# A change to a kernel

A Trainium2 kernel in Tile. Each change is traced through the code before it is run; then its result is given, and at the end why.

## The inputs

From the reference program:

~~~python
kernel_name = 'mk_conv_attn_hybrid_d4_conv_nhwc96_6cbbf9'
~~~

The reference program's inputs, by name, type and shape:

~~~text
x: float32 [4, 64, 64, 96]
L0_conv_W_in: float32 [384, 96]
L0_conv_conv_w: float32 [192, 192, 3, 3]
L0_conv_conv_b: float32 [192]
L0_conv_x_proj_w: float32 [38, 192]
L0_conv_dt_proj_w: float32 [192, 6]
L0_conv_dt_proj_b: float32 [192]
L0_conv_A_logs: float32 [192, 16]
L0_conv_Ds: float32 [192]
L0_conv_W_out: float32 [96, 192]
L1_conv_dw_kernel: float32 [3, 3, 1, 96]
L1_conv_dw_bias: float32 [96]
L1_conv_pw_kernel: float32 [1, 1, 96, 96]
L1_conv_pw_bias: float32 [96]
L1_conv_gamma: float32 [96]
L1_conv_beta: float32 [96]
L1_conv_moving_mean: float32 [96]
L1_conv_moving_var: float32 [96]
L2_attn_Wqkv: float32 [96, 288]
L2_attn_bqkv: float32 [288]
L2_attn_Wff: float32 [96, 96]
L2_attn_bff: float32 [96]
L2_ffn_W1: float32 [384, 96]
L2_ffn_b1: float32 [384]
L2_ffn_W2: float32 [96, 384]
L2_ffn_b2: float32 [96]
L3_attn_w1: float32 [192, 96]
L3_attn_bn1_gamma: float32 [192]
L3_attn_bn1_beta: float32 [192]
L3_attn_bn1_mean: float32 [192]
L3_attn_bn1_var: float32 [192]
L3_attn_r: float32 [192, 192]
L3_attn_i: float32 [192, 192]
L3_attn_rb: float32 [192]
L3_attn_ib: float32 [192]
L3_attn_w2: float32 [96, 192]
L3_attn_bn2_gamma: float32 [96]
L3_attn_bn2_beta: float32 [96]
L3_attn_bn2_mean: float32 [96]
L3_attn_bn2_var: float32 [96]
L3_ffn_W1: float32 [384, 96]
L3_ffn_b1: float32 [384]
L3_ffn_W2: float32 [96, 384]
L3_ffn_b2: float32 [96]
~~~

## The kernel

This version passes the check below. Parts that the changes do not touch are left out, as marked.

~~~python
from contextlib import ExitStack
from itertools import chain
import numpy as np
import concourse.bass as bass
import concourse.tile as tile
from concourse import mybir
from concourse._compat import with_exitstack
F32 = mybir.dt.float32
F16 = mybir.dt.float16
F8 = mybir.dt.float8e5
AF = mybir.ActivationFunctionType
ALU = mybir.AluOpType
PSUM = bass.MemoryType.PSUM
DRAM = bass.MemoryType.DRAM
NB = 4
HW = 64
L = HW * HW
C = 96
DI = 192
NS = 16
NG = DI // 8
RK = 6
BLK = 512
NBLK = L // BLK
# ... lines 25 to 29 left out
def tap_window(ky, kx, r0):
    dy, dx = ky - 1, kx - 1
    ra, rb = max(0, -dy - r0), min(RPB, HW - dy - r0)
    ca, cb = max(0, -dx), min(HW, HW - dx)
    return dy, dx, ra, rb, ca, cb
CH = 1024
NCH = L // CH
NEXT = "next"
LONG = "long"
class Region:
    def __init__(self, tc):
        self.tc, self.stack = tc, ExitStack()
    def sbuf(self, name):
        return self.stack.enter_context(self.tc.tile_pool(name=name, bufs=1, reuse_waits="tile"))
    def psum(self, name):
        return self.stack.enter_context(
            self.tc.tile_pool(name=name, bufs=1, space=PSUM, reuse_waits="tile")
        )
    def close(self):
        self.stack.close()
@with_exitstack
def layers(ctx: ExitStack, tc: tile.TileContext, a: dict, out):
    nc = tc.nc
    ca = ctx.enter_context(tc.tile_pool(name="a_const", bufs=1))
    cb = ctx.enter_context(tc.tile_pool(name="b_const", bufs=1))
    dr = ctx.enter_context(tc.tile_pool(name="dram", bufs=1, space=DRAM))
    ordered = [False]
    def const(name, shape, src, pool=None):
# ... lines 58 to 69 stand in the diff
    d4 = const("d4", [C, 2], a["ds"])
    nega = const("nega", [128, NG], a["a_logs"])
    nc.vector.tensor_scalar(d4, d4, 4.0, None, ALU.mult)
    nc.scalar.activation(nega, nega, AF.Exp)
    nc.vector.tensor_scalar(nega, nega, -1.0, None, ALU.mult)
    num = ca.tile([128, 4], F32, tag="num", name="num")
    for k, v in enumerate((1.0, -1.0, 1e-5, 1.5)):
        nc.vector.memset(num[:, k : k + 1], v)
    def dram(name, shape):
        return [dr.tile(shape, F32, tag=f"{name}{b}", name=f"{name}{b}") for b in range(NB)]
    delta_s = [dram("delta_s", [DI, L]), dram("deltaT_s", [DI, L])]
    du_s = [dram("du_s", [DI, L]), dram("duT_s", [DI, L])]
    bc_s = [dram("bc_s", [2 * NS, L]), dram("bcT_s", [2 * NS, L])]
    y_s = [dram("y_s", [DI, L]), dram("yT_s", [DI, L])]
    y2_s = dram("y2_s", [DI, L])
    ud_s = dram("ud_s", [DI, L])
    sz_s = dram("sz_s", [DI, L])
    x1 = dram("x1", [C, L])
    z_s = dram("z_s", [128, 3, N1 * N1])
    def natural_exp():
        ins = nc.scalar.preload_act_table_set("natural_log_exp_and_others")
        if not ordered[0]:
            tc.keep_in_program_order(ins)
    late = []
    def store(dst, src):
        late.append((dst, src))
    def flush():
        for dst, src in late:
# ... lines 98 to 149 stand in the diff
    us, xps, xbs, szs = {}, {}, {}, {}
    def bank_taker(pool, n):
        free = list(range(n))
        def take(name, rows=C, cols=BLK, held=()):
            while not free:
                yield NEXT
                if held:
                    yield from settle(held)
            k = free.pop(0)
            t = pool.tile([128, BLK], F32, tag=f"bank{k}", name=name)
            return t[:rows, :cols], lambda: free.append(k)
        return take
    def settle(held):
        while held:
            cost, f, args = held.pop()
            yield cost
            f(*args)
# ... lines 167 to 218 stand in the diff
                nc.sync.dma_start(
                    xb[:, : hi - lo, :],
                    x[:, lo * HW : hi * HW].rearrange("p (r w) -> p r w", w=HW),
                )
                return xb
            nxt = load_x(0)
            for i in range(NBLK):
                yield from until(lambda: i - 2 < count("conv") and i - 2 < count("z"))
# ... lines 227 to 230 left out
                xb = xbs[b, i] = nxt
                nc.scalar.activation(
                    xb[:, :n, :], xb[:, :n, :], AF.Identity, scale=gn[:, 0:1], bias=gn[:, 1:2]
                )
                xp = xps[b, i] = wk.tile([C, 2, RPB + 2, HW], F32, tag="xp", name="xp", bufs=2)
                for c in range(2):
                    for ra, rb in ((0, 5), (5, n)):
                        p, give = yield from take("p_xp", C, (rb - ra) * HW)
                        yield (0.8, 0, 0, 0)
                        nc.tensor.matmul(
                            p, lhsT=w_in[:, c * C : (c + 1) * C], rhs=xb[:, ra:rb, :],
# ... lines 242 to 245 left out
                        nc.scalar.copy(xp[:, c, ra:rb, :], p.rearrange("p (r w) -> p r w", w=HW))
                        give()
                done["project", b] = i + 1
                if i + 1 < NBLK:
                    yield from until(lambda: i - 1 < count("z"))
                    yield (0, 0, 0, 0, 1)
# ... lines 252 to 262 stand in the diff
                    nc.tensor.matmul(
                        p, lhsT=w_in[:, DI + c * C : DI + (c + 1) * C],
                        rhs=xb[:, r0 - lo : r0 - lo + RPB, :], start=True, stop=True,
# ... lines 266 to 268 left out
                    nc.scalar.copy(sz[:, c, :], p)
                    give()
                done["z", b] = i + 1
        def convolve():
            for i in range(NBLK):
                yield from until(lambda: i < count("project"))
                r0, lo, hi = rows_of(i)
                xp = xps.pop((b, i))
                for oc in range(2):
                    p, give = yield from take("p_conv")
                    pr = p.rearrange("p (r w) -> p r w", w=HW)
                    todo = [(t, kc) for t in conv_taps() for kc in range(2)]
                    for k, ((ky, kx), kc) in enumerate(todo):
# ... lines 282 to 284 left out
                        at = r0 + dy - lo
                        nc.tensor.matmul(
                            pr[:, ra:rb, ca_:cb_],
                            lhsT=conv_w[:, kc, ky * 3 + kx, oc * C : (oc + 1) * C],
                            rhs=xp[:, kc, at + ra : at + rb, ca_ + dx : cb_ + dx],
# ... lines 290 to 297 stand in the diff
                    yield (0, 0.68, 0, 0)
                    nc.scalar.activation(
                        u[:, oc, :], p, AF.Identity, bias=conv_b[:, oc : oc + 1]
                    )
                    give()
                done["u", b] = i + 1
        def k2(name, rows=C):
            return wk.tile([rows, BLK], F32, tag=name, name=name, bufs=2 * deep)
        soft = []
        def gates():
            for i in range(NBLK):
                yield from until(lambda: i < count("u") and i < count("z"))
                cols = slice(i * BLK, (i + 1) * BLK)
                u = us[b, i]
                sz = szs.pop((b, i))
                yield LONG
                flush()
                nc.scalar.activation(u, u, AF.Silu)
                nc.scalar.activation(sz, sz, AF.Silu)
                natural_exp()
# ... lines 318 to 322 left out
                for c in range(2):
                    ud = k2("ud")
# ... lines 325 to 357 left out
        def scan_inputs():
            for k in range(2 * NBLK):
                yield from until(lambda: soft)
                i, c = k // 2, k % 2
                rows, cols = slice(c * C, (c + 1) * C), slice(i * BLK, (i + 1) * BLK)
                e, r, w, lg, u = soft.pop(0)
                yield (0, 0, 1.25, 0)
                flush()
                done["back", b] = k // 2
                nc.gpsimd.tensor_tensor(w, w, e, ALU.subtract)
                yield (0, 0, 1.25, 0)
                nc.gpsimd.tensor_tensor(r, r, lg, ALU.add)
                yield (0, 0, 1.25, 0)
                nc.gpsimd.tensor_tensor(r, r, w, ALU.subtract)
                store(delta_s[0][b][rows, cols], r)
                yield (0, 0, 1.25, 0, 1.6)
                flush()
                nc.gpsimd.tensor_tensor(u, r, u, ALU.mult)
                store(du_s[0][b][rows, cols], u)
                done["soft" + str(c), b] = i + 1
            yield NEXT
            flush()
# ... lines 380 to 394 stand in the diff
            nxt.append(load_terms(k))
        yield NEXT
        yield NEXT
        sums = {}
        used = set()
        def gate(k, p, give, sz):
            nc.vector.tensor_tensor(sz, p, sz, ALU.mult)
            give()
            sums[k] = sz
        def add_up():
            held = []
# ... lines 406 to 412 stand in the diff
                for j, x in enumerate(nxt.pop(0)):
                    nc.tensor.matmul(p, lhsT=ident[:C, :C], rhs=x, start=(j == 0), stop=(j == 2))
                yield from settle(held)
                held.append(((0, 0, 0, 0.7), gate, (k, p, give, sz)))
                yield NEXT
                if k + 1 + ahead < 2 * NBLK:
                    yield (0, 0, 0, 0, 2.4)
                    nxt.append(load_terms(k + 1 + ahead))
            yield from settle(held)
        yield ("beside", add_up())
# ... lines 423 to 430 stand in the diff
                if c == 0:
                    p, give = yield from take("p_out")
                yield (0.9, 0, 0, 0)
                y = sums.pop(2 * i + c)
                nc.tensor.matmul(p, lhsT=w_out[:, c, :], rhs=y, start=(c == 0), stop=(c == 1))
                used.add(2 * i + c)
            yield NEXT
            yield (0, 0, 0, 0.7)
            nc.vector.tensor_tensor(xr, p, xr, ALU.add)
            give()
            yield NEXT
# ... lines 442 to 454 stand in the diff
    setup = ExitStack()
    tmp = setup.enter_context(tc.tile_pool(name="b_setup", bufs=4))
    tps = setup.enter_context(tc.tile_pool(name="b_setup_psum", bufs=1, space=PSUM))
    def scratch(name, shape):
        return tmp.tile(shape, F32, tag="w_tmp", name=name)
    def rsqrt(t, eps):
        nc.vector.tensor_scalar(t, t, eps, None, ALU.add)
        nc.scalar.activation(t, t, AF.Sqrt)
        nc.vector.reciprocal(t, t)
    pw = const("pw", [C, C], a["pw"], cb)
    dw = const("dw", [C, 9], a["dw"], cb)
    l1v = const("l1v", [C, 6], a["l1v"], cb)
    taps = cb.tile([C, 9, C], F32, tag="taps", name="taps")
    for t in range(9):
        nc.vector.tensor_scalar(taps[:, t, :], pw, dw[:, t : t + 1], None, ALU.mult)
    l1s = cb.tile([C, 2], F32, tag="l1s", name="l1s")
    nc.vector.tensor_copy(l1s[:, 0:1], l1v[:, 5:6])
    rsqrt(l1s[:, 0:1], 1e-3)
    nc.vector.tensor_tensor(l1s[:, 0:1], l1s[:, 0:1], l1v[:, 2:3], ALU.mult)
# ... lines 474 to 495 left out
        for k, shape in (("b1", [128, 3]), ("b2", [C, 1])):
# ... lines 497 to 511 left out
    nc.vector.tensor_tensor(bn1["mean"], bn1["mean"], bn1["gamma"], ALU.mult)
# ... lines 513 to 539 left out
    def evacuate(dst, src, relu=False):
        flip[0] ^= 1
        if ordered[0] or flip[0]:
            nc.scalar.activation(dst, src, AF.Relu if relu else AF.Copy)
        elif relu:
            nc.vector.tensor_scalar(dst, src, 0.0, None, ALU.max)
        else:
            nc.vector.tensor_copy(dst, src)
    def add_to(dst, src):
        (nc.gpsimd if ordered[0] else nc.vector).tensor_tensor(dst, dst, src, ALU.add)
    def rest(b, take, deep):
        outer = Region(tc)
        t = outer.sbuf(f"t{b}").tile([C, L], F32, tag="t", name="t")
        ready = {}
        def count(stage):
            return ready.get(stage, 0)
        def layer1(wk):
            x3 = x1[b].rearrange("p (r w) -> p r w", w=HW)
            def load(i):
                r0, lo, hi = rows_of(i)
# ... lines 560 to 565 stand in the diff
            def finish(i, p, give):
                nc.scalar.activation(
                    t[:, blk(i)], p, AF.Identity, scale=l1s[:, 0:1], bias=l1s[:, 1:2]
                )
                give()
# ... lines 571 to 583 stand in the diff
                    nc.tensor.matmul(
                        p3[:, ra:rb, ca_:cb_], lhsT=taps[:, ky * 3 + kx, :],
                        rhs=x[:, at + ra : at + rb, ca_ + dx : cb_ + dx],
# ... lines 587 to 590 left out
                held.append(((0, 0.68, 0, 0), finish, (i, p, give)))
            yield NEXT
            yield from settle(held)
        def layernorm(wk, hold, dst, source, result, previous=None):
            def half_of(h):
                half = range(h * NBLK // 2, (h + 1) * NBLK // 2)
                yield from until(lambda: count(source) > half[0])
                yield from until(lambda: h == 0 or (result, "var", 0) in ready)
                pv, give_v = yield from take("p_var", 128)
                held, squares = [], []
                def variance():
                    i, sq = squares.pop(0)
                    at = 32 * (i - half[0])
# ... lines 604 to 612 left out
                for i in half:
                    yield from until(lambda: count(source) > i)
                    pm, give = yield from take("p_mean", C, held=held)
# ... lines 616 to 633 left out
                nc.scalar.activation(y, pv, AF.Ln, bias=num[:, 2:3])
# ... lines 635 to 638 left out
                nc.vector.scalar_tensor_tensor(w, pv, 1e-5, w, ALU.add, ALU.mult)
                give_v()
                ready[result, "var", h] = True
# ... lines 642 to 644 left out
                (nc.gpsimd if ordered[0] else nc.vector).tensor_tensor(y, y, w, ALU.mult)
                yield NEXT
                yield NEXT
                def scale(i, pr, give):
                    kept = {} if dst.dtype == F32 else {"saturate": False}
                    nc.vector.tensor_tensor(dst[:, blk(i)], hold[:, blk(i)], pr, ALU.mult, **kept)
                    give()
                    ready[result] = i + 1
                held = []
# ... lines 654 to 660 stand in the diff
                yield from settle(held)
            return [half_of(0), half_of(1)]
        def attention(wk, ln):
            yield from until(lambda: count("ln_a") > 0)
            pg, give_g = yield from take("p_gram", C + 1, C + 1)
            before = None
            def gram(i, lt):
                for j in range(4):
                    nc.tensor.matmul(
                        pg, lhsT=lt[:, j, :], rhs=lt[:, j, :],
                        start=(i == 0 and j == 0), stop=(i == NBLK - 1 and j == 3),
                    )
            for i in range(NBLK):
                yield from until(lambda: count("ln_a") > i)
# ... lines 675 to 677 left out
                for j in range(4):
                    at = i * BLK + j * 128
                    nc.tensor.transpose(pt[:, j, :], ln[:C, at : at + 128], ident[:C, :C])
# ... lines 681 to 691 left out
                return wk.tile([rows, cols], F32, tag="at", name=name, bufs=5)
            step = (0.5, 0.3, 0, 0)
# ... lines 694 to 724 left out
            def add(i, p, give):
# ... lines 726 to 739 left out
        def feed_forward(wk, weights, q, source, result, write=None):
# ... lines 741 to 743 left out
            def first():
                for i in range(NBLK):
# ... lines 746 to 754 left out
                    for j in range(3):
# ... lines 756 to 762 left out
                        held.append(((0, 1.2, 0, 0), out_of, (j, p, give)))
                    yield from settle(held)
                    yield (0, 0, 1.8, 0)
                    h = wk.tile([128, 3, BLK], F8, tag="h8", name="h8", bufs=2)
                    engine.tensor_copy(h, y, saturate=False)
                    hs[i] = h
            def second():
                for i in range(NBLK):
                    yield from until(lambda: i in hs)
# ... lines 772 to 774 left out
                    h = hs.pop(i)
                    for j in range(3):
                        nc.tensor.matmul(
                            p, lhsT=w2[:, j, :], rhs=h[:, j, :], start=(j == 0), stop=(j == 2)
                        )
# ... lines 780 to 786 stand in the diff
                    engine.tensor_tensor(t[:, blk(i)], t[:, blk(i)], z, ALU.add)
                    if write is not None:
                        write(i)
                    ready[result] = i + 1
                yield NEXT
                flush()
            return [second(), first()]
        def filter_in(wk, ln):
            ln3 = ln.rearrange("p (n1 n2) -> p n1 n2", n2=N1)
            def third(hc):
                hs = slice(hc * N1, (hc + 1) * N1)
                yield from until(lambda: count("hb") >= hc)
                hb = wk.tile([128, N1, N1], F32, tag="hb", name="hb")
                z = wk.tile([128, N1, N1], F32, tag="z", name="z")
                def gate(k, p, give):
                    nc.vector.scalar_tensor_tensor(
                        hb[:, 8 * k : 8 * k + 8, :], p, 0.0,
                        filt[:, hs].unsqueeze(1).broadcast_to([128, 8, N1]), ALU.max, ALU.mult,
# ... lines 805 to 849 left out
        def filter_mid(wk, os_):
            def load(k0):
                z = wk.tile([128, 3, 4, N1], F32, tag="zl", name="zl", bufs=3)
                nc.sync.dma_start(
                    z.rearrange("p h k c -> p h (k c)"), z_s[b][:, :, k0 * N1 : (k0 + 4) * N1]
                )
                tw = wk.tile([128, 4, 128], F32, tag="tw", name="tw", bufs=3)
                nc.sync.dma_start(tw, a["dft2"][:, k0 : k0 + 4, :])
                return z, tw
            nxt = [load(0), load(4)]
# ... lines 860 to 870 left out
            for k0 in range(0, N1 + 4, 4):
                if k0 < N1:
# ... lines 873 to 887 left out
                    for j in range(4):
                        at = N1 * (j % 2)
# ... lines 890 to 935 left out
        def filter_out(wk, vs):
            t3 = t.rearrange("p (n1 n2) -> p n2 n1", n2=N1)
            def load(n0):
                tw = wk.tile([128, 4, N1], F32, tag="itw", name="itw", bufs=3 * deep)
                nc.sync.dma_start(tw, a["idft2"][:, n0 : n0 + 4, :])
                return tw
            nxt = [load(0), load(4), load(8)]
            yield NEXT
            yield NEXT
            def add(n0, p, give):
# ... lines 946 to 971 left out
        wk = mid.sbuf(f"mid{b}")
# ... lines 973 to 981 left out
        inner = Region(tc)
        yield [filter_in(inner.sbuf(f"filter_in{b}"), ln)], [inner, normal]
        wide, inner = Region(tc), Region(tc)
        os_ = wide.sbuf(f"os{b}").tile([128, N1, C], F32, tag="os", name="os")
        yield [filter_mid(inner.sbuf(f"filter_mid{b}"), os_), shift()], [inner]
        vs = wide.sbuf(f"vs{b}").tile([128, N1, C], F32, tag="vs", name="vs")
        yield [filter_turn(os_, vs)], []
        inner = Region(tc)
        yield [filter_out(inner.sbuf(f"filter_out{b}"), vs)], [inner, wide]
        def write(i):
            store(out[:, b * L + i * BLK : b * L + (i + 1) * BLK], t[:, blk(i)])
        last = Region(tc)
        wk = last.sbuf(f"last{b}")
        hold = wk.tile([C, L], F32, tag="hold", name="hold")
        q8 = wk.tile([C, L], F8, tag="q8", name="q8")
        ready["t4"] = NBLK
        yield [
# ... lines 999 to 1037 stand in the diff
        return slice(q * CH, (q + 1) * CH)
    halves = [(b, o) for b in range(NB) for o in ((0, 1) if b < NB - 1 else (1, 0))]
    phases = [(b, g, o) for b, o in halves for g in range(NG)]
    N = len(phases)
    dls, Bs, Ss, reps, pys, yss = {}, {}, {}, {}, {}, {}
    def load_delta(n, q):
        if n < N:
            b, g, o = phases[n]
            t = dls[n, q] = big.tile([128, CH], F32, tag="dl", name="dl", bufs=5)
            nc.sync.dma_start(
                t, delta_s[o][b][g * 8 : g * 8 + 8, chunk(q)].unsqueeze(0).broadcast_to([NS, 8, CH])
            )
    def load_du(n, q):
        if n < N:
            b, g, o = phases[n]
            t = Bs[n, q] = big.tile([128, CH], F32, tag="B", name="B", bufs=8)
            nc.sync.dma_start(
                t, du_s[o][b][g * 8 : g * 8 + 8, chunk(q)].unsqueeze(0).broadcast_to([NS, 8, CH])
# ... lines 1056 to 1076 left out
    def reduce(n, half):
        if n < 0:
            return
        py = pys[n, half] = ps.tile([128, BLK], F32, tag="py", name="py")
        for j in range(4):
            q, k = 2 * half + j // 2, j % 2
            nc.tensor.matmul(
                py[32 * j : 32 * j + 32, :], lhsT=red, rhs=Ss[n, q][:, k * BLK : (k + 1) * BLK],
                start=True, stop=True,
            )
    def result(n, half):
        if n >= 0:
            ys = yss[n, half] = big.tile([128, BLK], F32, tag="ys", name="ys", bufs=2)
            nc.scalar.copy(ys, pys.pop((n, half)))
    def store_result(n, half):
        if n < 0:
            return
        b, g, o = phases[n]
        ys = yss.pop((n, half))
        for j in range(4):
            i = 4 * half + j
# ... lines 1098 to 1183 stand in the diff
        load_delta(0, q)
        times_b(0, q)
    for q in range(NCH):
        load_rep(0, 1, q)
        load_du(1, q)
    with tc.manual_schedule():
        ordered[0] = True
        pa = decay(0, 0)
        for n in range(N + 1):
            h = n // NG
            end = n == N
            for q in range(NCH):
# ... lines 1196 to 1199 left out
                if n % NG == 0 and 0 < n < N and q > 0:
                    load_rep(h, 1, q - 1)
# ... lines 1202 to 1212 stand in the diff
                if end:
                    continue
                s = Ss[n, q] = big.tile([128, CH], F32, tag="S", name="S", bufs=5)
                nc.vector.tensor_tensor_scan(
                    s, pa, Bs[n, q], Ss[n, q - 1][:, CH - 1 : CH] if q else 0.0, ALU.mult, ALU.add
                )
                if q < 3:
# ... lines 1220 to 1235 stand in the diff
                if k > 0:
                    load_du(n + 2, k - 1)
                if n % NG == NG - 2:
# ... lines 1239 to 1245 left out
                nc.vector.tensor_tensor_scan(
                    pa[:, ::-1], pa[:, ::-1], Bs[n, q][:, ::-1],
                    edge if k else 0.0, ALU.mult, ALU.add,
                )
                if k < 3:
                    edge = big.tile([128, 1], F32, tag="edge", name="edge", bufs=2)
                    nc.vector.tensor_copy(edge, pa[:, 0:1])
                nc.vector.tensor_tensor(Ss[n, q], Ss[n, q], pa, ALU.add)
                if k > 0:
                    times_c(n, q + 1)
                if k == 3:
# ... lines 1257 to 1272 stand in the diff
    f = lambda v: np.ascontiguousarray(v)
    cols = lambda v, n: f(v.reshape(n, -1).T)
    o = {}
    o["xT"] = f(i["x"].reshape(NB * L, C).T)
    o["w_inT"] = f(i["L0_conv_W_in"].T)
    w = i["L0_conv_conv_w"].reshape(DI, 2, C, 9)
    o["convT"] = f(w.transpose(2, 1, 3, 0))
    o["conv_b"] = cols(i["L0_conv_conv_b"], 2)
    o["xprojT"] = f(i["L0_conv_x_proj_w"].reshape(RK + 2 * NS, 2, C).transpose(2, 1, 0))
    o["dt_wT"] = f(i["L0_conv_dt_proj_w"].T)
    o["dt_b"] = cols(i["L0_conv_dt_proj_b"], 2)
    o["a_logs"] = f(i["L0_conv_A_logs"].reshape(NG, 8, NS).transpose(2, 1, 0).reshape(128, NG))
    o["ds"] = cols(i["L0_conv_Ds"], 2)
    o["w_outT"] = f(i["L0_conv_W_out"].reshape(C, 2, C).transpose(2, 1, 0))
    ch = np.arange(C) // 3
    o["gavg"] = (ch[:, None] == ch[None, :]).astype(np.float32) / np.float32(3)
    o["red"] = (np.arange(128)[:, None] % 8 == np.arange(32)[None, :]).astype(np.float32)
# ... lines 1290 to 1300 stand in the diff
    o["dw"] = f(i["L1_conv_dw_kernel"].reshape(9, C).T)
    o["l1v"] = f(
        np.stack(
# ... lines 1304 to 1308 left out
    o["wk_a"] = f(np.concatenate([w[:, C : 2 * C], v[None, C : 2 * C]]))
    o["wv_a"] = f(np.concatenate([w[:, 2 * C :], v[None, 2 * C :]]))
# ... lines 1311 to 1319 left out
    for k in ("gamma", "beta", "mean", "var"):
# ... lines 1321 to 1329 left out
    turn = lambda k: np.exp(2j * np.pi * (k % L) / L)
    def pairs(m, axis):
# ... lines 1332 to 1344 left out
def kernel(**inputs):
# ... lines 1346 to 1349 left out
    for name, v in host_layout({k: np.asarray(v) for k, v in inputs.items()}).items():
        arrays[f"in_{name}"] = v
        args[name] = nc.dram_tensor(
# ... lines 1353 to 1359 left out
~~~

## The check

Each version is built for the chip and then run in the instruction-level simulator with its race detector on. The run must end, and the outputs must be finite and agree with the reference within bounds. A version can fail by a data race, a semaphore race, a deadlock, NaN or inf, wrong values, a read of memory that it has not written, or a refusal by the build. The simulator fills memory that was never written with NaN and refuses most reads of bytes that still belong to an earlier tile. Tile gives a tile its slot at its first write; tiles of one tag take their slots in the order in which the code first writes them, while other ready work may be reordered; a deadlock over slots is found when the kernel is built.

## Change 1, to the kernel above

~~~diff
--- before.py
+++ after.py
@@ -58,12 +58,7 @@
         t = (pool or ca).tile(shape, F32, tag=name, name=name)
         nc.sync.dma_start(t, src)
         return t
-    gavg = const("gavg", [C, C], a["gavg"])
-    w_in = const("w_in", [C, 2 * DI], a["w_inT"])
-    conv_w = const("conv_w", [C, 2, 9, DI], a["convT"])
     conv_b = const("conv_b", [C, 2], a["conv_b"])
-    xproj = const("xproj", [C, 2, RK + 2 * NS], a["xprojT"])
-    dt_w = const("dt_w", [RK, DI], a["dt_wT"])
     dt_b = const("dt_b", [C, 2], a["dt_b"])
     w_out = const("w_out", [C, 2, C], a["w_outT"])
     red = const("red", [128, 32], a["red"])
@@ -98,52 +93,38 @@
             nc.sync.dma_start(dst, src)
         late.clear()
     done = {}
-    def turn(pool, pairs, roomy):
-        width = CH if roomy else CH // 4
+    def turn(side, pairs):
+        width = L // 16
         w = width // HW
-        def load(k):
-            src = pairs[k][0]
-            t = pool.tile([C, L], F32, tag="turn", name="turn", bufs=2 if roomy else 1)
-            nc.sync.dma_start(t[: src.shape[0], :], src)
-            return t
-        def copy(o, t, q):
-            nc.scalar.copy(
-                o.rearrange("p (w h) -> p w h", h=HW),
-                t.rearrange("p (h w) -> p w h", w=HW)[:, q * w : (q + 1) * w, :],
-            )
-        nxt = None
-        for k, (src, dst) in enumerate(pairs):
-            if nxt is None:
-                yield (0, 0, 0, 0, 6.3)
-                nxt = load(k)
-                for _ in range(5):
-                    yield NEXT
-            t, nxt = nxt, None
-            if roomy and k + 1 < len(pairs):
-                yield (0, 0, 0, 0, 6.3)
-                nxt = load(k + 1)
+        t = side[:, :L]
+        for src, dst in pairs:
             n = src.shape[0]
+            yield (0, 0, 0, 0, 6.3)
+            nc.sync.dma_start(t[:n, :], src)
+            for _ in range(5):
+                yield NEXT
             for q in range(L // width):
                 yield (0, 1.94 * width / CH, 0, 0, 6.3 * width / L)
+                o = side[:n, L + (q % 2) * width : L + (q % 2 + 1) * width]
+                nc.scalar.copy(
+                    o.rearrange("p (w h) -> p w h", h=HW),
+                    t[:n, :].rearrange("p (h w) -> p w h", w=HW)[:, q * w : (q + 1) * w, :],
+                )
+                store(dst[:, q * width : (q + 1) * width], o)
+                yield NEXT
                 flush()
-                o = pool.tile([C, width], F32, tag="turned", name="turned", bufs=3 if roomy else 2)
-                copy(o[:n, :], t[:n, :], q)
-                store(dst[:, q * width : (q + 1) * width], o[:n, :])
-                if not roomy:
-                    yield NEXT
-                    flush()
-                    yield NEXT
-        yield NEXT
-        flush()
     def halves_of(src, dst):
         return [(src[k * C : (k + 1) * C, :], dst[k * C : (k + 1) * C, :]) for k in range(2)]
-    def turns(pool, b, roomy):
+    def turns(side, b):
+        yield from until(lambda: done.get(("back", b), 0) == NBLK)
         pairs = [(bc_s[0][b], bc_s[1][b])]
         for s in (delta_s, du_s):
             pairs += halves_of(s[0][b], s[1][b])
-        yield from turn(pool, pairs, roomy)
-    def turn_back(pool, b, roomy):
-        yield from turn(pool, halves_of(y_s[1][b], y2_s[b]), roomy)
+        yield from turn(side, pairs)
+        done["turns", b] = True
+    def turn_back(side, b):
+        yield from until(lambda: ("columns", b) in done)
+        yield from turn(side, halves_of(y_s[1][b], y2_s[b]))
     def rows_of(i):
         r0 = RPB * i
         return r0, max(r0 - 1, 0), min(r0 + RPB + 1, HW)
@@ -167,52 +148,60 @@
     def until(ready):
         while not ready():
             yield NEXT
-    def before_scans(b, wk, take, deep=1, more=0, prev=None):
+    kept = []
+    norm = {}
+    def group_norm(wk, take, images, ready):
+        n = len(images)
+        mv = ca.tile([C, n, 2], F32, tag=f"mv{n}", name="mv")
+        held = []
+        yield from until(ready)
+        for k, b in enumerate(images):
+            stats = wk.tile([C, NBLK, 6], F32, tag="stats", name="stats", bufs=2)
+            for i in range(NBLK):
+                xs = wk.tile([C, BLK], F32, tag="xs", name="xs", bufs=4)
+                nc.sync.dma_start(xs, a["xT"][:, b * L + i * BLK : b * L + (i + 1) * BLK])
+                nc.vector.bn_stats(stats[:, i, :], xs)
+                if i % 2 == 1 and n > 1:
+                    yield NEXT
+            nc.vector.bn_aggr(mv[:, k, :], stats.rearrange("p a b -> p (a b)"))
+        gn, d = (ca.tile([C, k, n], F32, tag=f"gn{k}{n}", name="gn") for k in (2, 3))
+        mean, var, t = (d[:, k, :] for k in range(3))
+        gavg = kept[0]
+        pm, give = yield from take("pm", C, n)
+        nc.tensor.matmul(pm, lhsT=gavg, rhs=mv[:, :, 0], start=True, stop=True)
+        nc.vector.tensor_copy(mean, pm)
+        give()
+        nc.vector.tensor_tensor(t, mv[:, :, 0], mean, ALU.subtract)
+        nc.vector.tensor_tensor(t, t, t, ALU.mult)
+        nc.vector.tensor_tensor(t, t, mv[:, :, 1], ALU.add)
+        pv, give = yield from take("pv", C, n)
+        nc.tensor.matmul(pv, lhsT=gavg, rhs=t, start=True, stop=True)
+        nc.vector.tensor_scalar(var, pv, 1e-5, None, ALU.add)
+        give()
+        nc.scalar.activation(var, var, AF.Sqrt)
+        natural_exp()
+        nc.vector.reciprocal(gn[:, 0, :], var)
+        nc.vector.tensor_tensor(gn[:, 1, :], mean, gn[:, 0, :], ALU.mult)
+        nc.vector.tensor_scalar(gn[:, 1, :], gn[:, 1, :], -1.0, None, ALU.mult)
+        for k, b in enumerate(images):
+            norm[b] = gn[:, :, k]
+    def before_scans(b, wk, take, deep=1, prev=None):
         x = a["xT"][:, b * L : (b + 1) * L]
-        xs_tag = "xs" if more else "ud"
+        if prev is None:
+            kept[:] = [
+                const("gavg", [C, C], a["gavg"], wk),
+                const("w_in", [C, 2 * DI], a["w_inT"], wk),
+                const("conv_w", [C, 2, 9, DI], a["convT"], wk),
+                const("xproj", [C, 2, RK + 2 * NS], a["xprojT"], wk),
+                const("dt_w", [RK, DI], a["dt_wT"], wk),
+            ]
+        gavg, w_in, conv_w, xproj, dt_w = kept
         def count(stage):
             before = NBLK if prev is None else done[stage, prev]
             return done.get((stage, b), 0) + before - NBLK
         def project():
-            stats = wk.tile([C, NBLK, 6], F32, tag="stats", name="stats")
-            held = []
-            for i in range(NBLK + 2):
-                if i >= 2:
-                    yield (0, 0, 0, 0.7)
-                    nc.vector.bn_stats(stats[:, i - 2, :], held[i - 2])
-                else:
-                    yield NEXT
-                if i < NBLK:
-                    yield (0, 0, 0, 0, 0.8)
-                    held.append(wk.tile([C, BLK], F32, tag=xs_tag, name="xs", bufs=2 * deep))
-                    nc.sync.dma_start(held[i], x[:, i * BLK : (i + 1) * BLK])
-            mv = wk.tile([C, 2], F32, tag="mv", name="mv")
-            nc.vector.bn_aggr(mv, stats.rearrange("p a b -> p (a b)"))
-            gn = wk.tile([C, 4], F32, tag="gn", name="gn", bufs=2)
-            pm, give = yield from take("pm", C, 1)
-            nc.tensor.matmul(pm, lhsT=gavg, rhs=mv[:, 0:1], start=True, stop=True)
-            yield NEXT
-            yield (0.5, 0.3, 1, 0)
-            nc.scalar.copy(gn[:, 2:3], pm)
-            give()
-            nc.gpsimd.tensor_tensor(gn[:, 3:4], mv[:, 0:1], gn[:, 2:3], ALU.subtract)
-            nc.gpsimd.tensor_tensor(gn[:, 3:4], gn[:, 3:4], gn[:, 3:4], ALU.mult)
-            nc.gpsimd.tensor_tensor(gn[:, 3:4], gn[:, 3:4], mv[:, 1:2], ALU.add)
-            pv, give = yield from take("pv", C, 1)
-            nc.tensor.matmul(pv, lhsT=gavg, rhs=gn[:, 3:4], start=True, stop=True)
-            yield NEXT
-            yield (0, 0, 0, 0.2)
-            nc.vector.tensor_scalar(gn[:, 3:4], pv, 1e-5, None, ALU.add)
-            give()
-            yield NEXT
-            yield LONG
-            nc.scalar.activation(gn[:, 3:4], gn[:, 3:4], AF.Sqrt)
-            natural_exp()
-            yield NEXT
-            yield (0, 0, 1, 0.2)
-            nc.vector.reciprocal(gn[:, 0:1], gn[:, 3:4])
-            nc.gpsimd.tensor_tensor(gn[:, 1:2], gn[:, 2:3], gn[:, 0:1], ALU.mult)
-            nc.gpsimd.tensor_scalar(gn[:, 1:2], gn[:, 1:2], -1.0, None, ALU.mult)
+            yield from until(lambda: b in norm)
+            gn = norm[b]
             def load_x(i):
                 _, lo, hi = rows_of(i)
                 xb = wk.tile([C, RPB + 2, HW], F32, tag="xb", name="xb", bufs=2)
@@ -252,11 +241,11 @@
                     nxt = load_x(i + 1)
         def project_z():
             for i in range(NBLK):
-                yield from until(lambda: (b, i) in xbs and i - deep - more < count("gate"))
+                yield from until(lambda: (b, i) in xbs and i - deep < count("gate"))
                 yield NEXT
                 r0, lo, hi = rows_of(i)
                 xb = xbs.pop((b, i))
-                sz = szs[b, i] = wk.tile([C, 2, BLK], F32, tag="sz", name="sz", bufs=deep + more)
+                sz = szs[b, i] = wk.tile([C, 2, BLK], F32, tag="sz", name="sz", bufs=deep)
                 for c in range(2):
                     p, give = yield from take("p_z")
                     yield (1, 0, 0, 0)
@@ -290,8 +279,8 @@
                             start=(k == 0), stop=(k == len(todo) - 1),
                         )
                     if oc == 0:
-                        yield from until(lambda: i - 2 - more < count("back"))
-                        u = us[b, i] = wk.tile([C, 2, BLK], F32, tag="u", name="u", bufs=2 + more)
+                        yield from until(lambda: i - 2 < count("back"))
+                        u = us[b, i] = wk.tile([C, 2, BLK], F32, tag="u", name="u", bufs=2)
                     else:
                         done["conv", b] = i + 1
                     yield NEXT
@@ -380,15 +369,16 @@
             done["back", b] = NBLK
             yield NEXT
         return [scan_inputs(), gates(), convolve(), project_z(), project()]
-    def post(wk, take, b, ahead):
-        def load(name, src, k, bufs):
+    def post(place, take, b, ahead):
+        yield from until(lambda: ("scans", b) in done)
+        def load(name, src, k):
             i, c = divmod(k, 2)
-            t = wk.tile([C, BLK], F32, tag=name, name=name, bufs=bufs)
+            t = place(name, k)
             nc.sync.dma_start(t, src[b][c * C : (c + 1) * C, i * BLK : (i + 1) * BLK])
             return t
         def load_terms(k):
             terms = (("y_in", y_s[0]), ("u_in", ud_s), ("y2_in", y2_s))
-            return [load(name, src, k, 1 + ahead) for name, src in terms]
+            return [load(name, src, k) for name, src in terms]
         nxt = []
         for k in range(1 + ahead):
             yield (0, 0, 0, 0, 2.4)
@@ -406,7 +396,7 @@
             for k in range(2 * NBLK):
                 yield from until(lambda: k < 2 or k - 2 in used)
                 yield (0, 0, 0, 0, 0.8)
-                sz = load("sz_in", sz_s, k, 2)
+                sz = load("sz_in", sz_s, k)
                 p, give = yield from take("p_y", C, held=held)
                 yield (2.4, 0, 0, 0)
                 flush()
@@ -423,8 +413,7 @@
         for i in range(NBLK):
             cols = slice(i * BLK, (i + 1) * BLK)
             p = None
-            flush()
-            xr = wk.tile([C, BLK], F32, tag="xr", name="xr", bufs=ahead)
+            xr = place("xr", i)
             nc.sync.dma_start(xr, a["xT"][:, b * L + i * BLK : b * L + (i + 1) * BLK])
             for c in range(2):
                 yield from until(lambda: 2 * i + c in sums)
@@ -442,13 +431,13 @@
             yield (0, 0.63, 0, 0, 1.6)
             nc.scalar.activation(xr, xr, AF.Relu)
             store(x1[b][:, cols], xr)
-        yield NEXT
-        flush()
-        yield NEXT
+            yield NEXT
+            flush()
+            done["x1", b] = i + 1
     ident = const("ident", [128, 128], a["ident"], cb)
     mean_w = const("mean_w", [C, 32], a["mean_w"], cb)
     centre = const("centre", [C, C], a["centre"], cb)
-    pick = const("pick", [128, 4, C], a["pick"], cb)
+    pick = const("pick", [128, C], a["pick"], cb)
     head_mask = const("head_mask", [C, C], a["head_mask"], cb)
     dft1 = const("dft1", [128, 2, N1], a["dft1"], cb)
     idft1 = const("idft1", [128, 2, N1], a["idft1"], cb)
@@ -560,6 +549,9 @@
                 x = wk.tile([C, RPB + 2, HW], F32, tag="x", name="x", bufs=2)
                 nc.sync.dma_start(x[:, : hi - lo, :], x3[:, lo:hi, :])
                 return x
+            def arrived(i):
+                return done.get(("x1", b), 0) >= min(i + 2, NBLK)
+            yield from until(lambda: arrived(0))
             nxt = load(0)
             yield NEXT
             held = []
@@ -571,13 +563,17 @@
                 ready["t1"] = i + 1
             for i in range(NBLK):
                 r0, lo, hi = rows_of(i)
-                x = nxt
+                if nxt is None:
+                    yield from until(lambda: arrived(i))
+                    nxt = load(i)
+                    yield NEXT
+                x, nxt = nxt, None
                 p, give = yield from take("p_l1", C, held=held)
                 p3 = p.rearrange("p (r w) -> p r w", w=HW)
                 for k, (ky, kx) in enumerate(conv_taps()):
                     if k % 3 == 0:
                         yield (2.4, 0, 0, 0, 0 if k else 1)
-                        if k == 0 and i + 1 < NBLK:
+                        if nxt is None and i + 1 < NBLK and arrived(i + 1):
                             nxt = load(i + 1)
                     dy, dx, ra, rb, ca_, cb_ = tap_window(ky, kx, r0)
                     at = r0 + dy - lo
@@ -654,7 +650,8 @@
                 for i in half:
                     pr, give = yield from take("p_rstd", C, held=held)
                     yield (1, 0, 0, 0)
-                    nc.tensor.matmul(pr, lhsT=pick[:, i - half[0], :], rhs=y, start=True, stop=True)
+                    at = slice(32 * (i - half[0]), 32 * (i - half[0]) + 32)
+                    nc.tensor.matmul(pr, lhsT=pick[at, :], rhs=y[at, :], start=True, stop=True)
                     yield from settle(held)
                     held.append(((0, 0, 0, 0.7), scale, (i, pr, give)))
                 yield NEXT
@@ -780,7 +777,7 @@
                     yield NEXT
                     yield (0, 1.1, 1.3, 0, 0.8 if write else 0)
                     flush()
-                    z = wk.tile([C, BLK], F16, tag="z16", name="z16", bufs=2)
+                    z = wk.tile([C, BLK], F16, tag="z16", name="z16")
                     nc.scalar.copy(z, p)
                     give()
                     nc.scalar.activation(z, z, AF.Identity, bias=b2)
@@ -999,39 +996,30 @@
             *feed_forward(wk, ffn3, q8, "q8_3", "t5", write),
             *layernorm(wk, hold, q8, "t4", "q8_3"),
         ], [last, outer]
-    def within(name, make):
+    def main_lane(take):
         region = Region(tc)
-        yield from make(region.sbuf(name))
-        yield NEXT
-        region.close()
-    def surroundings(b, take):
-        ahead = {0: (1, 2), 1: (3,)}.get(b, ())
-        def after():
-            yield from within(f"back{b}", lambda wk: turn_back(wk, b - 1, not ahead))
-            yield from within(f"post{b}", lambda wk: post(wk, take, b - 1, 1 if ahead else 2))
-        if b == 0:
-            yield [within("turn0", lambda wk: turns(wk, 0, True))], []
-            region = Region(tc)
-            wk = region.sbuf("pre12")
-            yield [
-                chain(*pair)
-                for pair in zip(*(before_scans(k, wk, take, 1, 1, j and ahead[0] or None) for j, k in enumerate(ahead)))
-            ], [region]
-        else:
-            region = Region(tc)
-            wk = region.sbuf(f"pre{ahead[0]}") if ahead else None
-            streams = [g for k in ahead for g in before_scans(k, wk, take)]
-            yield [after(), *streams], [region]
-        for k in ahead:
-            yield [within(f"turn{k}", lambda wk: turns(wk, k, True))], []
-        if b > 0:
-            yield from rest(b - 1, take, 1)
-    def last_back():
-        yield [within("back_last", lambda wk: turn_back(wk, NB - 1, True))], []
+        wk = region.sbuf("pre")
+        images = [before_scans(b, wk, take, prev=b - 1 if b > 1 else None) for b in range(1, NB)]
+        yield [chain(*parts) for parts in zip(*images)], [region]
+        for b in range(NB - 1):
+            yield from rest(b, take, 1)
+    def side_lane(take, side):
+        def place(name, k):
+            at = 8 if name == "xr" else 2 * ("y_in", "u_in", "y2_in", "sz_in").index(name) + k % 2
+            return side[:, at * BLK : (at + 1) * BLK]
+        steps = [turns(side, 0), turns(side, 1), turn_back(side, 0), post(place, take, 0, 1)]
+        steps += [turns(side, 2), turns(side, 3), turn_back(side, 1), post(place, take, 1, 1)]
+        steps += [turn_back(side, 2), post(place, take, 2, 1), turn_back(side, 3)]
+        for s in steps:
+            yield [s], []
     def tail():
         region = Region(tc)
         take = bank_taker(region.psum("tail_psum"), 8)
-        yield [within("tail_post", lambda wk: post(wk, take, NB - 1, 2))], []
+        inner = Region(tc)
+        wk = inner.sbuf("tail_post")
+        def place(name, k):
+            return wk.tile([C, BLK], F32, tag=name, name=name, bufs=3)
+        yield [post(place, take, NB - 1, 2)], [inner]
         yield from rest(NB - 1, take, 2)
         region.close()
     def chunk(q):
@@ -1098,86 +1086,99 @@
             nc.sync.dma_start(
                 y_s[o][b][g * 8 : g * 8 + 8, i * BLK : (i + 1) * BLK], ys[32 * j : 32 * j + 8, :]
             )
-    stages = []
-    streams = []
-    closing = []
+    lanes = []
+    class Lane:
+        def __init__(self, stages):
+            self.stages, self.streams, self.closing = stages, [], []
+        def live(self):
+            while not self.streams:
+                for r in self.closing:
+                    r.close()
+                self.closing = []
+                got = next(self.stages, None)
+                if got is None:
+                    return False
+                for g in got[0]:
+                    self.launch(g)
+                self.closing = got[1]
+            return True
+        def launch(self, gen):
+            s = [gen, None]
+            self.advance(s)
+            if s[1] is not None:
+                self.streams.append(s)
+        def advance(self, s):
+            s[1] = next(s[0], None)
+            while isinstance(s[1], tuple) and s[1][0] == "beside":
+                self.launch(s[1][1])
+                s[1] = next(s[0], None)
     credit = [0.0] * 5
     gains = [
-        (3, 1.6, 0.2, 0.4, 1), (3, 1.2, 0.8, 0.4, 1), (1, 1.8, 0.8, 0.4, 1), (3, 1.8, 0.8, 0.4, 1),
-        (3, 2.6, 2.2, 0.4, 1), (3, 2.0, 0.8, 0.4, 1), (3, 2.0, 0.8, 0.4, 1), (1, 2.0, 0.8, 0.4, 1),
+        (3, 1.6, 0.2, 0.8, 1.2), (3, 1.2, 0.8, 0.8, 1.2),
+        (1, 1.8, 0.8, 0.8, 1.2), (3, 1.8, 0.8, 0.8, 1.2),
+        (3, 2.6, 2.2, 0.8, 1.2), (3, 2.0, 0.8, 0.8, 1.2),
+        (3, 2.0, 0.8, 0.8, 1.2), (1, 2.0, 0.8, 0.8, 1.2),
     ]
     cap = (4.0, 3.4, 2.6, 1.4, 4.0)
-    def advance(s):
-        s[1] = next(s[0], None)
-        while isinstance(s[1], tuple) and s[1][0] == "beside":
-            launch(s[1][1])
-            s[1] = next(s[0], None)
-    def launch(gen):
-        s = [gen, None]
-        advance(s)
-        if s[1] is not None:
-            streams.append(s)
-    def begin(gens, regions):
-        for g in gens:
-            launch(g)
-        closing.extend(regions)
-    def stage():
-        while not streams:
-            for r in closing:
-                r.close()
-            closing.clear()
-            if not stages:
-                return False
-            got = next(stages[0], None)
-            if got is None:
-                stages.pop(0)
-            else:
-                begin(*got)
-        return True
     def pieces(step):
         for e in range(5):
             credit[e] = min(cap[e], credit[e] + gains[step][e])
-        if not stage():
-            return
-        for s in list(streams):
-            while s[1] is not None:
-                if s[1] == NEXT:
-                    advance(s)
-                    break
-                if s[1] == LONG:
-                    if step != 4:
+        for lane in list(lanes):
+            if not lane.live():
+                lanes.remove(lane)
+                continue
+            for s in list(lane.streams):
+                while s[1] is not None:
+                    if s[1] == NEXT:
+                        lane.advance(s)
                         break
-                    cost = (0, 5.0, 0, 0)
-                else:
-                    cost = s[1]
-                    if any(c > 0 and credit[e] < min(c, cap[e]) - 0.5 for e, c in enumerate(cost)):
-                        break
-                for e in range(len(cost)):
-                    credit[e] -= cost[e]
-                advance(s)
-            if s[1] is None:
-                streams.remove(s)
-    def drain():
+                    if s[1] == LONG:
+                        if step != 4:
+                            break
+                        cost = (0, 5.0, 0, 0)
+                    else:
+                        cost = s[1]
+                        if any(
+                            c > 0 and credit[e] < min(c, cap[e]) - 0.5 for e, c in enumerate(cost)
+                        ):
+                            break
+                    for e in range(len(cost)):
+                        credit[e] -= cost[e]
+                    lane.advance(s)
+                if s[1] is None:
+                    lane.streams.remove(s)
+    def drain(lanes):
         idle = 0
-        while stage():
+        lanes = list(lanes)
+        while lanes:
             idle += 1
-            assert idle < 3000, [(g[0].__name__, g[1], g[0].gi_frame.f_locals) for g in streams]
-            for s in list(streams):
-                while s[1] is not None:
-                    last = s[1]
-                    advance(s)
-                    if last == NEXT:
-                        break
-                if s[1] is None:
-                    streams.remove(s)
+            assert idle < 9000, [(g[0].__name__, g[1]) for x in lanes for g in x.streams]
+            for lane in list(lanes):
+                if not lane.live():
+                    lanes.remove(lane)
+                    continue
+                for s in list(lane.streams):
+                    while s[1] is not None:
+                        last = s[1]
+                        lane.advance(s)
+                        if last == NEXT:
+                            break
+                    if s[1] is None:
+                        lane.streams.remove(s)
     head = Region(tc)
-    begin(before_scans(0, head.sbuf("pre0"), bank_taker(head.psum("head_psum"), 8), 2), [head])
-    drain()
+    wk = head.sbuf("pre0")
+    take = bank_taker(head.psum("head_psum"), 8)
+    streams = before_scans(0, wk, take, 2)
+    streams.insert(0, group_norm(wk, take, (0,), lambda: True))
+    streams.append(group_norm(wk, take, (1, 2, 3), lambda: done.get(("conv", 0), 0) > 1))
+    drain([Lane(iter([(streams, [head])]))])
     core = ExitStack()
     big = core.enter_context(tc.tile_pool(name="scan", bufs=1))
     ps = core.enter_context(tc.tile_pool(name="scan_psum", bufs=1, space=PSUM))
     beside = Region(tc)
     take = bank_taker(beside.psum("beside_psum"), 3)
+    side = big.tile([C, 9 * BLK], F32, tag="side", name="side")
+    lanes += [Lane(side_lane(take, side)), Lane(main_lane(take))]
     for q in range(NCH):
         load_rep(0, 0, q)
         load_du(0, q)
@@ -1202,11 +1203,10 @@
                 later = decay(n, q + 1) if q < 3 else decay(n, 2)
                 if q == 0:
                     times_c(n - 1, 0)
+                if q == 1:
                     result(n - 1, 1)
-                if q == 1:
+                if q == 2:
                     store_result(n - 1, 1)
-                if q == 3:
-                    result(n - 1, 0)
                 times_b(n + 1, q)
                 if q == 2:
                     reduce(n - 1, 0)
@@ -1220,16 +1220,21 @@
                     pa = later
                 pieces(q)
             if end:
+                result(n - 1, 0)
                 store_result(n - 1, 0)
                 break
             if n % NG == 0 and n > 0:
                 load_rep(h, 1, 3)
-            if n % (2 * NG) == 1:
-                stages.append(surroundings(phases[n][0], take))
-            if n == N - NG + 1:
-                stages.append(last_back())
+            if n % NG == 1 and n > 1:
+                b, o = halves[h - 1]
+                if o == 1:
+                    done["columns", b] = True
+                if o == 1 and b < NB - 1:
+                    done["scans", b] = True
             for k, q in enumerate(reversed(range(NCH))):
                 if k == 0:
+                    result(n - 1, 0)
+                if k == 1:
                     store_result(n - 1, 0)
                 if k < 3:
                     load_delta(n + 1, 1 + k)
@@ -1257,16 +1262,15 @@
                     reduce(n, 1)
                 pieces(4 + k)
             pa = later
-            if n % (2 * NG) == 2 * NG - 4:
-                b = phases[n][0] + 1
-                if b < NB:
-                    assert done.get(("back", b), 0) == NBLK, (n, done)
-        drain()
+            if n % NG == NG - 4 and h + 1 < len(halves):
+                b, o = halves[h + 1]
+                assert done.get(("turns", b)) if o else done.get(("back", b)) == NBLK, (n, done)
+        done["scans", NB - 1] = True
+        drain(lanes)
     ordered[0] = False
     beside.close()
     core.close()
-    stages.append(tail())
-    drain()
+    drain([Lane(tail())])
 def kernel_body(tc: tile.TileContext, a: dict, out):
     layers(tc, a, out)
 def host_layout(i):
@@ -1290,11 +1294,7 @@
     o["ident"] = np.eye(128, dtype=np.float32)
     o["mean_w"] = np.full((C, 32), 1.0 / C, np.float32)
     o["centre"] = (np.eye(C) - 1.0 / C).astype(np.float32)
-    o["pick"] = f(
-        np.broadcast_to(
-            (np.arange(128)[:, None] == 32 * np.arange(4)[None, :])[:, :, None], (128, 4, C)
-        ).astype(np.float32)
-    )
+    o["pick"] = f(np.broadcast_to((np.arange(128) % 32 == 0)[:, None].astype(np.float32), (128, C)))
     head = np.arange(C) // 16
     o["head_mask"] = (head[:, None] == head[None, :]).astype(np.float32) * np.float32(16**-0.5)
     o["pw"] = f(i["L1_conv_pw_kernel"].reshape(C, C))
~~~

### Trace

1. Hunks in order.
- Constants: `gavg`, `w_in`, `conv_w`, `xproj`, `dt_w` leave pool `ca`.
- `turn`: uses one tile `side`; `t = side[:, :L]`, two staging slices of 256 columns; `turns` and `turn_back` gain `until` gates.
- New `group_norm` (tags `mv{n}`, `gn{k}{n}` in `ca`; `stats`, `xs` in `wk`; PSUM `pm`, `pv` with `n` columns). The five constants load into `wk` when `prev is None`. `project` reads `norm[b]`.
- `sz` bufs becomes `deep`, `u` bufs 2.
- `post`: tiles come from `place`; flush after each block; sets `done["x1", b]`.
- `pick` becomes `[128, C]`; `layer1` is gated by `arrived`; the `p_rstd` matmul takes 32 partitions.
- `z16` loses `bufs=2`.
- `main_lane`, `side_lane`, `Lane` replace the stage list; new gains.
- Head runs `group_norm` twice; `side` is `[96, 4608]` in `big`.
- `result`, `store_result` move later; `done["columns"]`, `done["scans"]`; new assert.
- Host `pick` is one at rows 0, 32, 64, 96.

2. Constants: who writes `kept` before it is read? `before_scans` is a plain function, so `before_scans(0, wk, take, 2)` loads all five into `pre0` before any `group_norm` step reads `kept[0]`. In `main_lane`, `prev` is None for b=1, so they reload into `pre`; b=2 and b=3 unpack the same list. `region` closes only after all chained streams end. `norm[b]` lives in `ca` under tags `gn21` and `gn23`, which outlive the head. Every read has its writer.

3. `group_norm`, n=1 and n=3. Tags `mv1`, `gn21`, `gn31` against `mv3`, `gn23`, `gn33`: no clash. `mv[:, k, :]` is written for every k before `rhs=mv[:, :, 0]`, an fp32 operand of step 2 along the free dimension, output `[96, n]`. `tensor_copy(mean, pm)` and `tensor_scalar(var, pv, ...)` take one PSUM input each on VectorE. The arithmetic matches the removed block: variance is `gavg` over `(m - mean)² + v`; `norm[b][:, 0:1]` is the scale, `[:, 1:2]` the bias. The first call has no yield after `until`, so it is wholly traced at launch, ahead of `project`. Tag `xs` with bufs 4 is written in code order and released by `bn_stats`. No fault.

4. `turn`. `width = 256`, `w = 4`, 16 trips. q=0 stages in columns 4096 to 4351, q=1 in 4352 to 4607, q=15 in 4352 to 4607; `side` has 4608. Is a slice overwritten before its store is traced? Each trip runs `store`, `yield NEXT`, `flush()`, so the DMA out is traced before the copy of q+2. `t[:n, :]` is loaded for n=32 or 96 and only `[:n]` is read. Tile tracks accesses to `side` and orders them; the `flush()` in each trip closes the question.

5. `place` in the side lane, `ahead=1`. Slices: `y_in` 0/1, `u_in` 2/3, `y2_in` 4/5, `sz_in` 6/7, `xr` 8. k=0 and k=1 are preloaded. At k=0 the three matmuls are traced, then `load_terms(2)` refills parity 0. At k=13 it loads 15; at k=14 `k + 1 + ahead` is 16, no load. `sz_in` for k waits on `k - 2 in used`, set after the `w_out` matmul that reads `sums[k-2]`. `xr` has one slice; block i is flushed before `place("xr", i+1)`. The next side step starts after the `beside` stream has ended too, since `live()` advances only on empty `streams`. Each overwrite follows its readers.

6. `arrived(i)`. Block i reads rows up to `r0 + RPB + 1`, so `x1` blocks i-1, i, i+1. `arrived(0)` needs count 2; `arrived(6)` and `arrived(7)` need 8. The count is set after `flush()`. In the tap loop `nxt is None` permits one load, and `x` has bufs 2 with at most two tiles live. Closed by `min(i + 2, NBLK)`.

7. The sliced matmul. `at` is 0:32, 32:64, 64:96, 96:128, the same for `pick[at, :]` and `y[at, :]`; output `[96, 512]` at partition 0. The Trainium skill (TensorE: Matmul & The Clock Gate) puts the tile row at the operands' start partition, one of 0/32/64/96, so all four are legal. Row 32j of `pick` is one, so `y[32j]` is broadcast as before. These are row tiles, and the Trainium skill (PSUM — Partial Sum Buffer) forbids two row tiles on one bank at once. Can that occur? Each `pr` comes from `take` with its own `bank{k}` tile. A bank returns only by `give()` after `scale` has read it on VectorE, and the next tile of that tag waits for that release. The `start=True` clear touches only this bank. Closed by `give()` in `scale`.

8. `z16` with one slot: written, biased and added to `t` within one trip, so the next tile waits on earlier-traced work only.

9. Moved `result`. `py` has one slot. Order in phase n: `reduce(n-1, 1)` at the end of phase n-1; `result(n-1, 1)` at q=1; `store_result` and `reduce(n-1, 0)` at q=2; `result(n-1, 0)` at k=0; `store_result` at k=1; `reduce(n, 1)` at k=3. Each `py` is read before the next is written. At `end`, `result` precedes `store_result`.

10. Gates. NG=24. At n=24h+1 the last phase of half h-1 is n-2, whose stores were traced by k=1 of phase n-1. Halves: (0,0),(0,1),...,(3,1),(3,0). `columns` fires at n=49, 97, 145, 169; `scans` for b<3 with them, when both orientations are done; `scans` 3 after the loop. No read of `y_s` is traced early.

11. Asserts. `turns` 0 is needed at n=20, 160 calls of `pieces`. Steps: 5 pairs × (5+16) = 105 minimum. Queue credit: 5 × 12.6 = 63 against 160 × 1.2 = 192, shared with the main lane. `back` 1 is needed at n=44; the passing assert asked for it at n=44 as well (`2 * NG - 4`), with image 1 starting after the turn. `turns` 2 at n=116 follows `post` 0, which starts after n=49; `turns` 3 at n=140; 536 calls remain for about 32 + 40 + 105 steps. The margins are wide, though several costs stand in lines left out.

12. Space. `side` adds 18,432 bytes per partition for the whole scan; `ca` sheds about 16.9 KB, reloaded in `pre0` and `pre` only; `pick` sheds 1,152 bytes. During `rest` the net is near zero, and turn pools no longer coexist with `pre`. The head gains `xs`, 8,192 bytes. The total cannot be formed from the printed lines.

13. Weighing. No traced access lacks a writer or an order. Residual risks, ranked: a build refusal for space or an assert (steps 11, 12), then a slot cycle under the manual schedule with two lanes sharing three banks, whose deciding lines are partly left out. The riskiest new access is the row-tile matmul on `pick[at, :]`, closed by `give()` after the VectorE read in `scale`. The forecast is a pass.

Verdict before the run: it passes the check (chance of passing: 66 in 100).

### Result

The version deadlocked.

~~~text
DeadlockException: Deadlock detected!
Tile xb_3673 (needed by I-3674, InstDMACopy from kernel.py::208) is waiting for a slot of tag 'xb' (without tag= or offset=, a tile's tag is its name) of pool 'pre' (bufs=2); all of that tag's slots are held by xb_3082, xb_3473.
If the tiles on a line above must be live at the same time, raise bufs= for their tag or give some of them another tag.
  line 1356, in kernel: with tile.TileContext(nc) as tc:
~~~

## Trying a fix

The message says that the load at line 208 needs `xb_3673` in pool `pre`, while `xb_3082` and `xb_3473` hold both slots of tag `xb`. Inside an image, `load_x(i + 1)` waits for `i - 1 < count("z")`, so at most one older tile is unread. At the seam of `chain(*parts)` no such gate stands. Block 7 of one image is loaded once z blocks 0 to 5 are traced, and `project` may end with tiles 6 and 7 still unread by `project_z`. The next image's `project` now waits only for `b in norm`, which the head has already set, so `load_x(0)` follows at once. The removed statistics steps used to delay it. A repair can supply the same gate for block 0, `-2 < count("z")`, where `count` includes `prev`. Putting it before the load keeps two slots. The seams of `sz` and `u` already have gates through `count`.

~~~diff
--- before.py
+++ after.py
@@ -201,5 +201,5 @@
             return done.get((stage, b), 0) + before - NBLK
         def project():
-            yield from until(lambda: b in norm)
+            yield from until(lambda: b in norm and count("z") > -2)
             gn = norm[b]
             def load_x(i):
~~~

`load_x(0)` now comes after z block 6 of the previous image, so only tile 7 is held; block 1 already waits for z block 7. Images 0 and 1 have `prev=None` and a count of 0, so they do not wait. No space is added. The wait may move the asserts on `back` and `turns` slightly, and a hidden bank cycle between `post` and `layer1`, or a space refusal, remains possible. A pass is more likely than not. Chance of passing: 66 in 100.

The patched version passed the check.

The run confirms that gating block 0 closes the deadlock, and that the asserts and the space hold. The patched version was not run on a chip. It does not show which hand-over failed. The patch cures the fault for the check: the seam gets the gate that blocks inside an image have. It gives up loading the next image's first block before z block 6 of the previous image. Raising `bufs` for `xb` to 3 is another, untested place.

## Why change 1 failed

The rule, inferred from the message and the code: under `tc.manual_schedule()`, a tile's first write must be traced after the last reader of the slot it takes, if that reader depends on the write or on work written behind it on its engine. Before the change the same load had no gate either. Ten trips and a `LONG` in the statistics block delayed it, and `more=1` let `project_z` run further ahead. The Trainium skill (DMA: Bandwidth & Descriptors) puts a DMA's wait on the issuing sequencer.

On a chip. The build stops while the instructions are being ordered, so no program exists and nothing reaches a chip.

The trace in hindsight. No step visited `xb`. Step 3 said "The arithmetic matches the removed block" and closed with "No fault". It took the removed part of `project` as arithmetic and never listed its yields. Step 2 followed the chained images only for `kept`, the close of `region` and the lifetime of `norm`. Step 1 listed the smaller `sz` and `u`, and no step followed what the loss of `more` does to `project_z`.

The printed code shows the gap. `nxt = load_x(0)` stands above the loop's `until(lambda: i - 2 < count("conv") and i - 2 < count("z"))`. Counting live `xb` tiles at a hand-over between chained images gives up to three against `bufs=2`.

Step 13 did list "a slot cycle", but tied it to "two lanes sharing three banks" and to lines left out. The lines that the repair needed were printed. Its sentence "No traced access lacks a writer or an order" does not cover the fault of `load_x(0)` at a hand-over: the reads that free its slot can be traced after the load that takes it.

Three miscounts had no consequence. In step 11 the assert at n=20 follows 21 phases, so 168 calls, not 160. In the same step 540 calls remain from the flag at n=49 to the assert at n=116, not 536: four in phase 49 and eight in each of 67 phases. In step 12 `ca` sheds 16,816 bytes, about 16.8 KB.

To carry over. When a change removes or shortens the preamble of a stream that is chained across images under a manual schedule, count the live tiles of each tag at the hand-over. Check that the prefetch before the loop is held back as the prefetch inside it is, by a gate of its own or by other steps that always come first, or that the tag has a slot for each tile that can be live.
